# A change to a kernel

A Trainium2 kernel in Tile for eight cores. Each change is traced through the code before it is run; then its result is given, and at the end why.

## The inputs

The reference program's inputs, by name, type and shape, before any split over the cores:

~~~text
L0_attn_x: bfloat16 [1, 2048, 256]
L0_attn_w_qkv: bfloat16 [768, 256]
L0_attn_w_out: bfloat16 [256, 256]
L0_ffn_rg_w: bfloat16 [16, 256]
L0_ffn_ru_w: bfloat16 [16, 256]
L0_ffn_extra_scale: bfloat16 [16]
L0_ffn_extra_bias: bfloat16 [16]
L0_ffn_Wg: bfloat16 [16, 176, 256]
L0_ffn_Wu: bfloat16 [16, 176, 256]
L0_ffn_Wd: bfloat16 [16, 256, 176]
L0_ffn_Sg: bfloat16 [352, 256]
L0_ffn_Su: bfloat16 [352, 256]
L0_ffn_Sd: bfloat16 [256, 352]
L0_c: bfloat16 [1, 256]
L0_wmod: bfloat16 [256, 1536]
~~~

## The kernel

This version passes the check below. Lines that stand in the diff are not repeated here, as marked.

~~~python
# ... lines 1 to 5 stand in the diff
F32 = mybir.dt.float32
AF = mybir.ActivationFunctionType
ALU = mybir.AluOpType
AX = mybir.AxisListType
NEG = -1.0e30
def input_shard_spec():
    return {}
def _tables():
    qa = np.arange(64)[:, None]
    ka = np.arange(128)[None, :]
# ... lines 16 to 40 stand in the diff
    tab_np, small_np, exp_np = _tables()
# ... lines 42 to 308 stand in the diff
            nc.vector.tensor_tensor(
                out=on[:].rearrange("p (h d) -> p h d", h=16),
                in0=po3[:, :, 0:16],
                in1=rc[:].unsqueeze(2).to_broadcast([128, 16, 16]),
                op=ALU.mult,
            )
# ... lines 315 to 460 stand in the diff
~~~

## The check

Each version is built for the chip and then run in the instruction-level simulator with its race detector on. The run must end, and the outputs must be finite and agree with the reference within bounds. A version can fail by a data race, a semaphore race, a deadlock, NaN or inf, wrong values, a read of memory that it has not written, or a refusal by the build. The simulator fills memory that was never written with NaN and refuses most reads of bytes that still belong to an earlier tile. Tile gives a tile its slot at its first write; tiles of one tag take their slots in the order in which the code first writes them, while other ready work may be reordered; a deadlock over slots is found when the kernel is built.

## Change 1, to the kernel above

~~~diff
--- before.py
+++ after.py
@@ -1,5 +1,6 @@
 import numpy as np
 import ml_dtypes
+from contextlib import ExitStack
 from concourse import mybir
 import concourse.bass as bass
 BF = mybir.dt.bfloat16
@@ -16,25 +17,19 @@
     ok = (ka >= qa) & (ka <= qa + 64)
     std = np.where(ok, 0.0, NEG).astype(np.float32)
     first = np.where(ok & (ka >= 64), 0.0, NEG).astype(np.float32)
-    tab = np.zeros((8, 128, 512), np.float32)
+    tab = np.zeros((8, 128, 256), np.float32)
     for r in range(8):
         f = first if r == 0 else std
         tab[r, :, 0:128] = np.eye(128)
-        tab[r, :, 128:256] = np.concatenate([std, std], 0)
-        tab[r, :, 256:384] = np.concatenate([f, std], 0)
-        tab[r, :, 384:448] = std.T
-        tab[r, :, 448:512] = f.T
+        tab[r, :, 128:192] = std.T
+        tab[r, :, 192:256] = f.T
+    p = np.arange(128)
     small = np.zeros((128, 18), np.float32)
-    p = np.arange(128)
     small[:, 0] = (p % 32) < 16
-    small[:, 1] = np.where((p % 32) == 16, -1.0, 0.0)
+    small[:, 1] = (p % 32) >= 16
     small[:, 2:18] = np.arange(16)[None, :]
     exp16 = (np.arange(128)[None, :] // 8 == np.arange(16)[:, None]).astype(np.float32)
-    return (
-        tab.astype(ml_dtypes.bfloat16),
-        small,
-        exp16.astype(ml_dtypes.bfloat16),
-    )
+    return tab.astype(ml_dtypes.bfloat16), small, exp16.astype(ml_dtypes.bfloat16)
 def kernel(tc, ins, outs):
     nc = tc.nc
     x = ins["L0_attn_x"]
@@ -42,267 +37,252 @@
     tab = nc.inline_tensor(tab_np, name="c_tab")
     small = nc.inline_tensor(small_np, name="c_small")
     exp16 = nc.inline_tensor(exp_np, name="c_exp16")
-    from contextlib import ExitStack
     with ExitStack() as es:
         es.enter_context(nc.allow_non_contiguous_dma(reason="weights in reduced layouts"))
         cst = es.enter_context(tc.tile_pool(name="cst", bufs=1))
         wk = es.enter_context(tc.tile_pool(name="wk", bufs=3))
-        ps = es.enter_context(tc.tile_pool(name="ps", bufs=7, space=bass.MemoryType.PSUM))
-        psy = es.enter_context(tc.tile_pool(name="psy", bufs=1, space=bass.MemoryType.PSUM))
+        ps = es.enter_context(tc.tile_pool(name="ps", bufs=8, space=bass.MemoryType.PSUM))
         def bank(dt=F32):
             n = 512 if dt == F32 else 1024
             return ps.tile([128, n], dt, tag="b", name="b")
+        def ct(shape, dt, name):
+            return cst.tile(shape, dt, name=name)
         pid = nc.sync.partition_id()
-        xo = cst.tile([128, 2, 256], BF, name="xo")
+        xo = ct([128, 2, 256], BF, "xo")
         nc.sync.dma_start(out=xo[:], in_=x[0, bass.ds(pid * 256, 256), :].rearrange("(n p) d -> p n d", p=128))
-        xh = cst.tile([64, 256], BF, name="xh")
+        xh = ct([64, 256], BF, "xh")
         nc.sync.dma_start(out=xh[:], in_=x[0, bass.ds((pid * 256 + 1984) % 2048, 64), :])
-        ctab = cst.tile([128, 512], BF, name="ctab")
+        ctab = ct([128, 256], BF, "ctab")
         nc.sync.dma_start(out=ctab[:], in_=tab[bass.ds(pid, 1), :, :].rearrange("o p f -> (o p) f"))
-        cc = cst.tile([128, 2], BF, name="cc")
+        cc = ct([128, 2], BF, "cc")
         nc.scalar.dma_start(out=cc[:], in_=ins["L0_c"][0, :].rearrange("(k p) -> p k", p=128))
-        wmod = cst.tile([128, 2, 1536], BF, name="wmod")
-        nc.scalar.dma_start(out=wmod[:], in_=ins["L0_wmod"][:, :].rearrange("(k p) f -> p k f", p=128))
-        csm = cst.tile([128, 18], F32, name="csm")
-        nc.scalar.dma_start(out=csm[:], in_=small[:, :])
-        cex = cst.tile([16, 128], BF, name="cex")
-        nc.scalar.dma_start(out=cex[:], in_=exp16[:, :])
-        bias_sb = cst.tile([128, 16], BF, name="bias_sb")
-        nc.scalar.dma_start(out=bias_sb[:], in_=ins["L0_ffn_extra_bias"][:].unsqueeze(0).to_broadcast([128, 16]))
-        scale_sb = cst.tile([128, 16], BF, name="scale_sb")
-        nc.scalar.dma_start(out=scale_sb[:], in_=ins["L0_ffn_extra_scale"][:].unsqueeze(0).to_broadcast([128, 16]))
-        wqkv = cst.tile([128, 2, 768], BF, name="wqkv")
+        wm3 = ins["L0_wmod"][:, :].rearrange("(k p) f -> p k f", p=128)
+        wmod = ct([128, 2, 1536], BF, "wmod")
+        nc.scalar.dma_start(out=wmod[:, :, 0:512], in_=wm3[:, :, 0:512])
+        nc.scalar.preload_act_table_set("natural_log_exp_and_others")
+        csm = ct([128, 18], F32, "csm")
+        nc.gpsimd.dma_start(out=csm[:], in_=small[:, :])
+        cex = ct([16, 128], BF, "cex")
+        nc.gpsimd.dma_start(out=cex[:], in_=exp16[:, :])
+        bias_sb = ct([128, 16], BF, "bias_sb")
+        nc.gpsimd.dma_start(out=bias_sb[:], in_=ins["L0_ffn_extra_bias"][:].unsqueeze(0).to_broadcast([128, 16]))
+        scale_sb = ct([128, 16], BF, "scale_sb")
+        nc.gpsimd.dma_start(out=scale_sb[:], in_=ins["L0_ffn_extra_scale"][:].unsqueeze(0).to_broadcast([128, 16]))
+        wqkv = ct([128, 2, 768], BF, "wqkv")
         nc.sync.dma_start_transpose(out=wqkv[:], in_=ins["L0_attn_w_qkv"][:, :])
-        wo = cst.tile([128, 2, 256], BF, name="wo")
+        nc.sync.dma_start(out=wmod[:, :, 512:1536], in_=wm3[:, :, 512:1536])
+        wo = ct([128, 2, 256], BF, "wo")
         nc.sync.dma_start_transpose(out=wo[:], in_=ins["L0_attn_w_out"][:, :])
-        rg = cst.tile([128, 2, 16], BF, name="rg")
-        nc.sync.dma_start_transpose(out=rg[:], in_=ins["L0_ffn_rg_w"][:, :])
-        ru = cst.tile([128, 2, 16], BF, name="ru")
-        nc.sync.dma_start_transpose(out=ru[:], in_=ins["L0_ffn_ru_w"][:, :])
-        sg = cst.tile([128, 2, 352], BF, name="sg")
+        rgu = ct([128, 2, 2, 16], BF, "rgu")
+        nc.sync.dma_start_transpose(out=rgu[:, 0], in_=ins["L0_ffn_rg_w"][:, :])
+        nc.sync.dma_start_transpose(out=rgu[:, 1], in_=ins["L0_ffn_ru_w"][:, :])
+        sg = ct([128, 2, 352], BF, "sg")
         nc.sync.dma_start_transpose(out=sg[:], in_=ins["L0_ffn_Sg"][:, :])
-        su = cst.tile([128, 2, 352], BF, name="su")
+        su = ct([128, 2, 352], BF, "su")
         nc.sync.dma_start_transpose(out=su[:], in_=ins["L0_ffn_Su"][:, :])
-        wgT = cst.tile([128, 2, 2816], BF, name="wgT")
+        wgT = ct([128, 2, 2816], BF, "wgT")
         nc.sync.dma_start_transpose(out=wgT[:], in_=ins["L0_ffn_Wg"][:, :, :].rearrange("e i h -> (e i) h"))
-        wuT = cst.tile([128, 2, 2816], BF, name="wuT")
+        wuT = ct([128, 2, 2816], BF, "wuT")
         nc.sync.dma_start_transpose(out=wuT[:], in_=ins["L0_ffn_Wu"][:, :, :].rearrange("e i h -> (e i) h"))
-        sd = cst.tile([128, 3, 256], BF, name="sd")
+        sd = ct([128, 3, 256], BF, "sd")
         for k, c0 in enumerate((0, 128, 224)):
             nc.sync.dma_start_transpose(out=sd[:, k : k + 1, :], in_=ins["L0_ffn_Sd"][:, c0 : c0 + 128])
-        wd = cst.tile([128, 256, 22], BF, name="wd")
-        for q in range(8):
-            nc.sync.dma_start(out=wd[q:128:8, :, :], in_=ins["L0_ffn_Wd"][:, :, 22 * q : 22 * q + 22])
+        wd = [ct([128, 128, 22], BF, f"wd{hh}") for hh in range(2)]
+        for hh in range(2):
+            for q in range(8):
+                nc.sync.dma_start(
+                    out=wd[hh][q:128:8, :, :], in_=ins["L0_ffn_Wd"][:, 128 * hh : 128 * hh + 128, 22 * q : 22 * q + 22]
+                )
         ident = ctab[:, 0:128]
-        maskA = [ctab[:, 256:384], ctab[:, 128:256]]
-        maskT = ctab[:, 384:448]
-        maskT0 = ctab[:, 448:512]
-        colmask = csm[:, 0:1]
-        negcol = csm[:, 1:2]
+        maskT = ctab[:, 128:192]
+        maskT0 = ctab[:, 192:256]
+        even = csm[:, 0:1]
+        odd = csm[:, 1:2]
         iota = csm[:, 2:18]
-        epsc = cst.tile([128, 1], F32, name="epsc")
+        epsc = ct([128, 1], F32, "epsc")
         nc.vector.memset(epsc[:], 1e-5)
-        th = cst.tile([128, 2], F32, name="th")
+        mv = ct([128, 3, 2], F32, "mv")
+        nc.vector.memset(mv[:], 1.0)
+        warm = ct([128, 512], BF, "warm")
+        nc.vector.memset(warm[:], 0.0)
+        va = ct([128, 4, 16, 17], BF, "va")
+        nc.gpsimd.memset(va[:], 1.0)
+        pw = bank()
+        for _ in range(10):
+            nc.tensor.matmul(pw[:], lhsT=warm[:, 0:128], rhs=warm[:], start=True, stop=True)
+        th = ct([128, 2], F32, "th")
         nc.scalar.activation(out=th[:], in_=cc[:], func=AF.Exp, scale=-1.0)
-        s2 = cst.tile([128, 2], F32, name="s2")
+        s2 = ct([128, 2], F32, "s2")
         nc.vector.tensor_scalar(out=s2[:], in0=th[:], scalar1=1.0, scalar2=None, op0=ALU.add)
         nc.vector.reciprocal(out=s2[:], in_=s2[:])
-        sc = cst.tile([128, 2], BF, name="sc")
+        sc = ct([128, 2], BF, "sc")
         nc.vector.tensor_tensor(out=sc[:], in0=s2[:], in1=cc[:], op=ALU.mult)
-        scb = cst.tile([128, 2, 128], BF, name="scb")
-        nc.vector.tensor_copy(out=scb[:], in_=sc[:].unsqueeze(2).to_broadcast([128, 2, 128]))
-        pm = bank()
-        for n, j in enumerate((0, 1, 3, 4)):
-            for k in range(2):
-                for kk in range(2):
+        scb = ct([128, 2, 128], BF, "scb")
+        nc.gpsimd.tensor_copy(out=scb[:], in_=sc[:].unsqueeze(2).to_broadcast([128, 2, 128]))
+        def mod_cols(js, name):
+            pm = bank()
+            for n, j in enumerate(js):
+                for k in range(2):
+                    for kk in range(2):
+                        nc.tensor.matmul(
+                            pm[:, 2 * n + k : 2 * n + k + 1],
+                            lhsT=wmod[:, kk, 256 * j + 128 * k : 256 * j + 128 * k + 128],
+                            rhs=sc[:, kk : kk + 1],
+                            start=(kk == 0),
+                            stop=(kk == 1),
+                        )
+            m = ct([128, 4], F32, name)
+            nc.vector.tensor_copy(out=m[:, 0:2], in_=pm[:, 0:2])
+            nc.vector.tensor_scalar(out=m[:, 2:4], in0=pm[:, 2:4], scalar1=1.0, scalar2=None, op0=ALU.add)
+            return m
+        modA = mod_cols((0, 1), "modA")
+        st = ct([128, 3, 6], F32, "st")
+        rs = ct([128, 3], F32, "rs")
+        lnv = ct([128, 3], F32, "lnv")
+        srcs = [(xo[:, 0, :], 128), (xo[:, 1, :], 128), (xh[:], 64)]
+        for n, (s_, np_) in enumerate(srcs):
+            nc.vector.bn_stats(out=st[:np_, n, :], in_=s_)
+        for n, (s_, np_) in enumerate(srcs):
+            nc.vector.bn_aggr(out=mv[:np_, n, :], in_=st[:np_, n, :])
+        nc.scalar.activation(out=lnv[:], in_=mv[:, :, 1], func=AF.Ln, bias=epsc[:])
+        nc.scalar.activation(out=rs[:], in_=lnv[:], func=AF.Exp, scale=-0.5)
+        xn = ct([128, 3, 256], BF, "xn")
+        for n, (s_, np_) in enumerate(srcs):
+            nc.vector.tensor_scalar(
+                out=xn[:np_, n, :], in0=s_, scalar1=mv[:np_, n, 0:1], scalar2=rs[:np_, n : n + 1], op0=ALU.subtract, op1=ALU.mult
+            )
+        hT = ct([128, 2, 320], BF, "hT")
+        for k in range(2):
+            ptr = bank(BF)
+            for n in (0, 1):
+                nc.tensor.transpose(out=ptr[:, 64 + 128 * n : 192 + 128 * n], in_=xn[:, n, 128 * k : 128 * k + 128], identity=ident)
+            nc.tensor.transpose(out=ptr[:, 0:64], in_=xn[0:64, 2, 128 * k : 128 * k + 128], identity=ident[0:64, 0:64])
+            if k == 0:
+                nc.vector.tensor_scalar(
+                    out=hT[:, k, :], in0=ptr[:, 0:320], scalar1=modA[:, 2 + k : 3 + k], scalar2=modA[:, k : k + 1], op0=ALU.mult, op1=ALU.add
+                )
+            else:
+                nc.scalar.activation(
+                    out=hT[:, k, :], in_=ptr[:, 0:320], func=AF.Identity, scale=modA[:, 2 + k : 3 + k], bias=modA[:, k : k + 1]
+                )
+        kT = ct([128, 2, 320], BF, "kT")
+        qP = ct([128, 2, 2, 256], BF, "qP")
+        pq = bank()
+        for m in range(2):
+            for k in range(2):
+                nc.tensor.matmul(
+                    pq[:, 256 * m : 256 * m + 256],
+                    lhsT=wqkv[:, k, 128 * m : 128 * m + 128],
+                    rhs=hT[:, k, 64:320],
+                    start=(k == 0),
+                    stop=(k == 1),
+                )
+        pq3 = pq[:].rearrange("p (m t) -> p m t", m=2)
+        nc.scalar.activation(out=qP[:, :, 0, :], in_=pq3, func=AF.Copy, scale=even)
+        nc.vector.tensor_scalar(out=qP[:, :, 1, :], in0=pq3, scalar1=odd, scalar2=None, op0=ALU.mult)
+        for m in range(2):
+            pk = bank()
+            for k in range(2):
+                nc.tensor.matmul(
+                    pk[:, 0:320], lhsT=wqkv[:, k, 256 + 128 * m : 384 + 128 * m], rhs=hT[:, k, :], start=(k == 0), stop=(k == 1)
+                )
+            if m == 0:
+                nc.scalar.copy(out=kT[:, m, :], in_=pk[:, 0:320])
+            else:
+                nc.vector.tensor_copy(out=kT[:, m, :], in_=pk[:, 0:320])
+        pTs = []
+        for cp in range(2):
+            pT = ct([128, 4, 2, 2, 2, 64], BF, f"pT{cp}")
+            pTs.append(pT)
+            pbs = [bank() for _ in range(4)]
+            for g in range(4):
+                pb4 = pbs[g][:].rearrange("p (n q) -> p n q", n=8)
+                if cp == 0:
+                    for s, mk in ((0, maskT0), (1, maskT)):
+                        nc.tensor.matmul(
+                            pb4[:, 4 * s : 4 * s + 4],
+                            lhsT=ident,
+                            rhs=mk.unsqueeze(1).to_broadcast([128, 4, 64]),
+                            start=(s == 0),
+                            stop=False,
+                            skip_group_check=True,
+                        )
+                else:
                     nc.tensor.matmul(
-                        pm[:, 2 * n + k : 2 * n + k + 1],
-                        lhsT=wmod[:, kk, 256 * j + 128 * k : 256 * j + 128 * k + 128],
-                        rhs=sc[:, kk : kk + 1],
-                        start=(kk == 0),
-                        stop=(kk == 1),
+                        pb4, lhsT=ident, rhs=maskT.unsqueeze(1).to_broadcast([128, 8, 64]), start=True, stop=False, skip_group_check=True
                     )
-        mod = cst.tile([128, 8], F32, name="mod")
-        nc.vector.tensor_copy(out=mod[:], in_=pm[:, 0:8])
-        nc.vector.tensor_scalar(out=mod[:, 2:4], in0=pm[:, 2:4], scalar1=1.0, scalar2=None, op0=ALU.add)
-        nc.vector.tensor_scalar(out=mod[:, 6:8], in0=pm[:, 6:8], scalar1=1.0, scalar2=None, op0=ALU.add)
+            for s in range(2):
+                c = 2 * cp + s
+                for m in range(2):
+                    for g in range(4):
+                        pb5 = pbs[g][:].rearrange("p (s m a q) -> p s m a q", s=2, m=2, a=2)
+                        nc.tensor.matmul(
+                            pb5[:, s, m],
+                            lhsT=kT[32 * g : 32 * g + 32, m, 64 * c : 64 * c + 128],
+                            rhs=qP[32 * g : 32 * g + 32, m, :, 64 * c : 64 * c + 64],
+                            start=False,
+                            stop=(m == 1 and s == 1),
+                            skip_group_check=True,
+                        )
+            for g in range(4):
+                nc.scalar.activation(out=pT[:, g].rearrange("p s m a q -> p (s m a q)"), in_=pbs[g][:], func=AF.Exp, scale=0.25)
+            if cp == 0:
+                for vp in range(2):
+                    pv = bank()
+                    for s in range(2):
+                        c = 2 * vp + s
+                        for k in range(2):
+                            nc.tensor.matmul(
+                                pv[:, 256 * s : 256 * s + 256],
+                                lhsT=hT[:, k, 64 * c : 64 * c + 128],
+                                rhs=wqkv[:, k, 512:768],
+                                start=(k == 0),
+                                stop=(k == 1),
+                            )
+                    nc.vector.tensor_copy(
+                        out=va[:, 2 * vp : 2 * vp + 2, :, 0:16], in_=pv[:].rearrange("p (s h d) -> p s h d", s=2, h=16)
+                    )
         pg = bank()
         for n, j in enumerate((2, 5)):
             for kk in range(2):
                 nc.tensor.matmul(
-                    pg[:, 256 * n : 256 * n + 256],
-                    lhsT=scb[:, kk, :],
-                    rhs=wmod[:, kk, 256 * j : 256 * j + 256],
-                    start=(kk == 0),
-                    stop=(kk == 1),
-                )
-        sgn = cst.tile([128, 512], F32, name="sgn")
-        nc.vector.tensor_scalar(out=sgn[:], in0=pg[:], scalar1=0.0, scalar2=2.0, op0=ALU.is_ge, op1=ALU.mult)
-        mag = cst.tile([128, 512], F32, name="mag")
-        nc.scalar.activation(out=mag[:], in_=pg[:], func=AF.Abs)
-        nc.vector.tensor_scalar(out=mag[:], in0=mag[:], scalar1=0.25, scalar2=None, op0=ALU.max)
-        gab = cst.tile([128, 512], F32, name="gab")
-        nc.vector.scalar_tensor_tensor(out=gab[:], in0=sgn[:], scalar=-1.0, in1=mag[:], op0=ALU.add, op1=ALU.mult)
-        def layernorm(src, out, np_):
-            st = wk.tile([128, 6], F32, tag="st", name="st")
-            mv = wk.tile([128, 2], F32, tag="mv", name="mv")
-            rs = wk.tile([128, 1], F32, tag="rs", name="rs")
-            nc.vector.bn_stats(out=st[:np_, :], in_=src)
-            nc.vector.bn_aggr(out=mv[:np_, :], in_=st[:np_, :])
-            ln = wk.tile([128, 1], F32, tag="ln", name="ln")
-            nc.scalar.activation(out=ln[:np_, :], in_=mv[:np_, 1:2], func=AF.Ln, bias=epsc[:np_, :])
-            nc.scalar.activation(out=rs[:np_, :], in_=ln[:np_, :], func=AF.Exp, scale=-0.5)
-            nc.vector.tensor_scalar(out=out, in0=src, scalar1=mv[:np_, 0:1], scalar2=rs[:np_, :], op0=ALU.subtract, op1=ALU.mult)
-        xn = cst.tile([128, 2, 256], BF, name="xn")
-        xnh = cst.tile([64, 256], BF, name="xnh")
-        layernorm(xh[:], xnh[:], 64)
-        for n in range(2):
-            layernorm(xo[:, n, :], xn[:, n, :], 128)
-        hT = cst.tile([128, 2, 320], BF, name="hT")
-        ptr = bank(BF)
-        ptr3 = ptr[:, 0:640].rearrange("p (k t) -> p k t", k=2)
-        for k in range(2):
-            nc.tensor.transpose(out=ptr3[:, k, 0:64], in_=xnh[:, 128 * k : 128 * k + 128], identity=ident[0:64, 0:64])
-            for n in range(2):
-                nc.tensor.transpose(out=ptr3[:, k, 64 + 128 * n : 192 + 128 * n], in_=xn[:, n, 128 * k : 128 * k + 128], identity=ident)
-        for k in range(2):
-            nc.vector.tensor_scalar(
-                out=hT[:, k, :], in0=ptr3[:, k, :], scalar1=mod[:, 2 + k : 3 + k], scalar2=mod[:, k : k + 1], op0=ALU.mult, op1=ALU.add
-            )
-        def head_cols(k, off, m):
-            a = wqkv[:, k, off + 64 * m : off + 64 * m + 64]
-            return a
-        qT = cst.tile([128, 4, 256], BF, name="qT")
-        kT = cst.tile([128, 4, 320], BF, name="kT")
-        wpad = cst.tile([128, 2, 2, 16, 32], BF, name="wpad")
-        nc.gpsimd.memset(wpad[:, 0], 0.0)
-        nc.gpsimd.memset(wpad[:, 1], 0.0)
-        for k in range(2):
-            nc.gpsimd.tensor_copy(
-                out=wpad[:, k, :, :, 0:16], in_=wqkv[:, k, 0:512].rearrange("p (a h d) -> p a h d", a=2, h=16)
-            )
-        for mp in range(2):
-            pq = bank()
-            for m in (2 * mp, 2 * mp + 1):
-                for k in range(2):
-                    nc.tensor.matmul(
-                        pq[:, 256 * (m % 2) : 256 * (m % 2) + 256],
-                        lhsT=wpad[:, k, 0, 4 * m : 4 * m + 4, :].rearrange("p h d -> p (h d)"),
-                        rhs=hT[:, k, 64:320],
-                        start=(k == 0),
-                        stop=(k == 1),
-                    )
-            nc.scalar.copy(out=qT[:, 2 * mp : 2 * mp + 2, :].rearrange("p m t -> p (m t)"), in_=pq[:])
-        for m in range(4):
-            pk = bank()
-            for k in range(2):
-                nc.tensor.matmul(
-                    pk[:, 0:320],
-                    lhsT=wpad[:, k, 1, 4 * m : 4 * m + 4, :].rearrange("p h d -> p (h d)"),
-                    rhs=hT[:, k, :],
-                    start=(k == 0),
-                    stop=(k == 1),
-                )
-            nc.scalar.activation(out=kT[:, m, :], in_=pk[:, 0:320], func=AF.Identity, bias=negcol)
-        va = cst.tile([128, 4, 16, 17], BF, name="va")
-        nc.gpsimd.memset(va[:], 1.0)
+                    pg[:, 256 * n : 256 * n + 256], lhsT=scb[:, kk, :], rhs=wmod[:, kk, 256 * j : 256 * j + 256], start=(kk == 0), stop=(kk == 1)
+                )
+        gsb = ct([128, 512], F32, "gsb")
+        nc.vector.tensor_copy(out=gsb[:], in_=pg[:])
+        sgn = ct([128, 512], F32, "sgn")
+        nc.gpsimd.tensor_scalar(out=sgn[:], in0=gsb[:], scalar1=0.0, scalar2=2.0, op0=ALU.is_ge, op1=ALU.mult)
+        ngs = ct([128, 512], F32, "ngs")
+        nc.gpsimd.tensor_scalar(out=ngs[:], in0=gsb[:], scalar1=-1.0, scalar2=0.25, op0=ALU.mult, op1=ALU.max)
+        mag = ct([128, 512], F32, "mag")
+        nc.gpsimd.tensor_tensor(out=mag[:], in0=ngs[:], in1=gsb[:], op=ALU.max)
+        gab = ct([128, 512], F32, "gab")
+        nc.gpsimd.tensor_scalar(out=sgn[:], in0=sgn[:], scalar1=-1.0, scalar2=None, op0=ALU.add)
+        nc.gpsimd.tensor_tensor(out=gab[:], in0=sgn[:], in1=mag[:], op=ALU.mult)
+        woG = ct([128, 2, 256], BF, "woG")
+        nc.gpsimd.tensor_tensor(out=woG[:], in0=wo[:], in1=gab[:, 0:256].unsqueeze(1).to_broadcast([128, 2, 256]), op=ALU.mult)
+        modB = mod_cols((3, 4), "modB")
+        x2 = ct([128, 2, 256], F32, "x2")
+        oT = ct([128, 2, 256], BF, "oT")
+        gT = ct([128, 2, 256], BF, "gT")
+        paos = []
         for cp in range(2):
-            pv = bank()
-            for s in range(2):
-                c = 2 * cp + s
-                for k in range(2):
-                    nc.tensor.matmul(
-                        pv[:, 256 * s : 256 * s + 256],
-                        lhsT=hT[:, k, 64 * c : 64 * c + 128],
-                        rhs=wqkv[:, k, 512:768],
-                        start=(k == 0),
-                        stop=(k == 1),
-                    )
-                nc.vector.tensor_copy(
-                    out=va[:, c, :, 0:16], in_=pv[:, 256 * s : 256 * s + 256].rearrange("p (h d) -> p h d", h=16)
-                )
-        x2 = cst.tile([128, 2, 256], F32, name="x2")
-        qB = cst.tile([128, 4, 256], BF, name="qB")
-        npad = cst.tile([128, 2, 4, 4, 32], BF, name="npad")
-        nc.gpsimd.memset(npad[:], 0.0)
-        oT = cst.tile([128, 2, 256], BF, name="oT")
-        for cp in range(2):
-            for j in range(4):
-                pa = bank()
-                pa3 = pa[:].rearrange("p (m k) -> p m k", m=4)
-                nc.tensor.matmul(
-                    pa3, lhsT=ident, rhs=maskA[cp].unsqueeze(1).to_broadcast([128, 4, 128]), start=True, stop=False, skip_group_check=True
-                )
-                for m in range(4):
-                    for s in range(2):
-                        c = 2 * cp + s
-                        nc.tensor.matmul(
-                            pa3[64 * s : 64 * s + 64, m, :],
-                            lhsT=qT[32 * j : 32 * j + 16, m, 64 * c : 64 * c + 64],
-                            rhs=kT[32 * j : 32 * j + 16, m, 64 * c : 64 * c + 128],
-                            start=False,
-                            stop=(m == 3 and s == 1),
-                            skip_group_check=True,
-                        )
-                nc.vector.tensor_reduce(out=npad[:, cp, :, j, 16:17], in_=pa3, axis=AX.X, op=ALU.max)
-            pt = bank()
-            for m in range(4):
-                nc.tensor.matmul(
-                    pt[:, 128 * m : 128 * m + 128],
-                    lhsT=npad[:, cp, m, :, :].rearrange("p j d -> p (j d)"),
-                    rhs=ident,
-                    start=True,
-                    stop=True,
-                )
-            nc.vector.tensor_tensor(
-                out=qB[:, :, 128 * cp : 128 * cp + 128],
-                in0=pt[:].rearrange("p (m t) -> p m t", m=4),
-                in1=qT[:, :, 128 * cp : 128 * cp + 128],
-                op=ALU.add,
-            )
-            pT = wk.tile([128, 4, 2, 4, 64], BF, tag="pT", bufs=2, name="pT")
-            for j in range(4):
-                pb = bank()
-                pb4 = pb[:].rearrange("p (s m q) -> p s m q", s=2, m=4)
-                if cp == 0:
-                    for s, mk in ((0, maskT0), (1, maskT)):
-                        nc.tensor.matmul(
-                            pb4[:, s], lhsT=ident, rhs=mk.unsqueeze(1).to_broadcast([128, 4, 64]), start=(s == 0), stop=False, skip_group_check=True
-                        )
-                else:
-                    nc.tensor.matmul(
-                        pb[:].rearrange("p (n q) -> p n q", n=8),
-                        lhsT=ident,
-                        rhs=maskT.unsqueeze(1).to_broadcast([128, 8, 64]),
-                        start=True,
-                        stop=False,
-                        skip_group_check=True,
-                    )
-                for m in range(4):
-                    for s in range(2):
-                        c = 2 * cp + s
-                        nc.tensor.matmul(
-                            pb4[:, s, m, :],
-                            lhsT=kT[32 * j : 32 * j + 32, m, 64 * c : 64 * c + 128],
-                            rhs=qB[32 * j : 32 * j + 32, m, 64 * c : 64 * c + 64],
-                            start=False,
-                            stop=(m == 3 and s == 1),
-                            skip_group_check=True,
-                        )
-                nc.scalar.activation(out=pT[:, j].rearrange("p s m q -> p (s m q)"), in_=pb[:], func=AF.Exp, scale=0.25)
             po = bank()
             po3 = po[:, 0:272].rearrange("p (h d) -> p h d", h=16)
-            for s in range(2):
-                c = 2 * cp + s
-                for h in range(16):
-                    nc.tensor.matmul(
-                        po3[64 * s : 64 * s + 64, h, :],
-                        lhsT=pT[:, h % 4, s, h // 4, :],
-                        rhs=va[:, c, h, :],
-                        start=True,
-                        stop=True,
-                        skip_group_check=True,
-                    )
+            for g in range(4):
+                for m in range(2):
+                    for a in range(2):
+                        h = 8 * m + 2 * g + a
+                        for s in range(2):
+                            c = 2 * cp + s
+                            nc.tensor.matmul(
+                                po3[64 * s : 64 * s + 64, h, :],
+                                lhsT=pTs[cp][:, g, s, m, a, :],
+                                rhs=va[:, c, h, :],
+                                start=True,
+                                stop=True,
+                                skip_group_check=True,
+                            )
             rc = wk.tile([128, 16], F32, tag="rc", name="rc")
             nc.vector.reciprocal(out=rc[:], in_=po3[:, :, 16])
             on = wk.tile([128, 256], BF, tag="on", name="on")
@@ -315,146 +295,160 @@
             pot = bank(BF)
             for k in range(2):
                 nc.tensor.transpose(out=pot[:, 128 * k : 128 * k + 128], in_=on[:, 128 * k : 128 * k + 128], identity=ident)
-            nc.scalar.copy(out=oT[:, :, 128 * cp : 128 * cp + 128], in_=pot[:, 0:256].rearrange("p (k t) -> p k t", k=2))
+            nc.vector.tensor_copy(out=oT[:, :, 128 * cp : 128 * cp + 128], in_=pot[:, 0:256].rearrange("p (k t) -> p k t", k=2))
             pao = bank()
-            for k in range(2):
-                nc.tensor.matmul(
-                    pao[:, 0:256], lhsT=oT[:, k, 128 * cp : 128 * cp + 128], rhs=wo[:, k, :], start=(k == 0), stop=(k == 1)
-                )
-            nc.vector.tensor_tensor(out=x2[:, cp, :], in0=pao[:, 0:256], in1=gab[:, 0:256], op=ALU.mult)
-            nc.gpsimd.tensor_tensor(out=x2[:, cp, :], in0=x2[:, cp, :], in1=xo[:, cp, :], op=ALU.add)
-        yn = cst.tile([128, 2, 256], BF, name="yn")
-        gT = cst.tile([128, 2, 256], BF, name="gT")
+            nc.tensor.matmul(pao[:, 0:256], lhsT=ident, rhs=xo[:, cp, :], start=True, stop=False)
+            for k in range(2):
+                nc.tensor.matmul(pao[:, 0:256], lhsT=oT[:, k, 128 * cp : 128 * cp + 128], rhs=woG[:, k, :], start=False, stop=(k == 1))
+            st2 = wk.tile([128, 6], F32, tag="st2", name="st2")
+            mv2 = wk.tile([128, 2], F32, tag="mv2", name="mv2")
+            l2 = wk.tile([128, 1], F32, tag="l2", name="l2")
+            r2_ = wk.tile([128, 1], F32, tag="r2_", name="r2_")
+            nc.vector.bn_stats(out=st2[:], in_=pao[:, 0:256])
+            nc.vector.bn_aggr(out=mv2[:], in_=st2[:])
+            nc.scalar.activation(out=l2[:], in_=mv2[:, 1:2], func=AF.Ln, bias=epsc[:])
+            nc.scalar.activation(out=r2_[:], in_=l2[:], func=AF.Exp, scale=-0.5)
+            yn = wk.tile([128, 256], BF, tag="yn", name="yn")
+            nc.vector.tensor_scalar(
+                out=yn[:], in0=pao[:, 0:256], scalar1=mv2[:, 0:1], scalar2=r2_[:], op0=ALU.subtract, op1=ALU.mult
+            )
+            nc.scalar.copy(out=x2[:, cp, :], in_=pao[:, 0:256])
+            p2 = bank(BF)
+            for k in range(2):
+                nc.tensor.transpose(out=p2[:, 128 * k : 128 * k + 128], in_=yn[:, 128 * k : 128 * k + 128], identity=ident)
+            nc.vector.tensor_scalar(
+                out=gT[:, 0, 128 * cp : 128 * cp + 128], in0=p2[:, 0:128], scalar1=modB[:, 2:3], scalar2=modB[:, 0:1], op0=ALU.mult, op1=ALU.add
+            )
+            nc.scalar.activation(
+                out=gT[:, 1, 128 * cp : 128 * cp + 128], in_=p2[:, 128:256], func=AF.Identity, scale=modB[:, 3:4], bias=modB[:, 1:2]
+            )
+        pr = bank()
+        pr4 = pr[:, 0:64].rearrange("p (n a e) -> p n a e", n=2, a=2)
         for n in range(2):
-            layernorm(x2[:, n, :], yn[:, n, :], 128)
-            p2 = bank(BF)
-            for k in range(2):
-                nc.tensor.transpose(out=p2[:, 128 * k : 128 * k + 128], in_=yn[:, n, 128 * k : 128 * k + 128], identity=ident)
-            for k in range(2):
-                nc.vector.tensor_scalar(
-                    out=gT[:, k, 128 * n : 128 * n + 128],
-                    in0=p2[:, 128 * k : 128 * k + 128],
-                    scalar1=mod[:, 6 + k : 7 + k],
-                    scalar2=mod[:, 4 + k : 5 + k],
-                    op0=ALU.mult,
-                    op1=ALU.add,
-                )
-        pr = bank()
-        pr3 = pr[:, 0:64].rearrange("p (n e) -> p n e", n=2)
-        for n in range(2):
-            for a, w in enumerate((rg, ru)):
-                for k in range(2):
-                    nc.tensor.matmul(
-                        pr3[:, n, 16 * a : 16 * a + 16], lhsT=gT[:, k, 128 * n : 128 * n + 128], rhs=w[:, k, :], start=(k == 0), stop=(k == 1)
-                    )
-        rt = cst.tile([128, 2, 16], F32, name="rt")
-        nc.scalar.activation(out=rt[:], in_=pr3[:, :, 0:16], func=AF.Exp, scale=-1.0)
+            for k in range(2):
+                nc.tensor.matmul(pr4[:, n], lhsT=gT[:, k, 128 * n : 128 * n + 128], rhs=rgu[:, :, k, :], start=(k == 0), stop=(k == 1))
+        rt = ct([128, 2, 16], F32, "rt")
+        nc.scalar.activation(out=rt[:], in_=pr4[:, :, 0, :], func=AF.Exp, scale=-1.0)
+        gs = ct([128, 2, 16], F32, "gs")
+        nc.vector.tensor_copy(out=gs[:], in_=pr4[:, :, 0, :])
+        ug = ct([128, 2, 16], F32, "ug")
+        nc.vector.tensor_tensor(out=ug[:], in0=pr4[:, :, 1, :], in1=gs[:], op=ALU.mult)
         nc.vector.tensor_scalar(out=rt[:], in0=rt[:], scalar1=1.0, scalar2=None, op0=ALU.add)
         nc.vector.reciprocal(out=rt[:], in_=rt[:])
-        r1 = cst.tile([128, 2, 16], F32, name="r1")
-        nc.vector.tensor_tensor(out=r1[:], in0=rt[:], in1=pr3[:, :, 0:16], op=ALU.mult)
-        r2 = cst.tile([128, 2, 16], F32, name="r2")
-        nc.vector.tensor_tensor(out=r2[:], in0=r1[:], in1=pr3[:, :, 16:32], op=ALU.mult)
-        r3 = cst.tile([128, 2, 16], F32, name="r3")
+        r2 = ct([128, 2, 16], F32, "r2")
+        nc.vector.tensor_tensor(out=r2[:], in0=rt[:], in1=ug[:], op=ALU.mult)
+        rm = ct([128, 2], F32, "rm")
+        nc.vector.tensor_reduce(out=rm[:], in_=r2[:], axis=AX.X, op=ALU.max, apply_absolute_value=True, negate=True)
+        r3 = ct([128, 2, 16], F32, "r3")
         nc.vector.scalar_tensor_tensor(out=r3[:], in0=r2[:], scalar=-1.0, in1=r2[:], op0=ALU.mult, op1=ALU.max)
-        rm = cst.tile([128, 2], F32, name="rm")
-        nc.vector.tensor_reduce(out=rm[:], in_=r3[:], axis=AX.X, op=ALU.max)
-        r4 = cst.tile([128, 2, 16], F32, name="r4")
-        nc.vector.tensor_tensor(out=r4[:], in0=r3[:], in1=rm[:].unsqueeze(2).to_broadcast([128, 2, 16]), op=ALU.subtract)
-        r5 = cst.tile([128, 2, 16], F32, name="r5")
-        nc.scalar.activation(out=r5[:], in_=r4[:], func=AF.Exp)
-        rsum = cst.tile([128, 2], F32, name="rsum")
-        nc.vector.tensor_reduce(out=rsum[:], in_=r5[:], axis=AX.X, op=ALU.add)
-        rinv = cst.tile([128, 2], F32, name="rinv")
-        nc.vector.reciprocal(out=rinv[:], in_=rsum[:])
-        prob = cst.tile([128, 2, 16], F32, name="prob")
-        nc.vector.tensor_tensor(out=prob[:], in0=r5[:], in1=rinv[:].unsqueeze(2).to_broadcast([128, 2, 16]), op=ALU.mult)
-        bia = cst.tile([128, 2, 16], F32, name="bia")
-        nc.vector.tensor_tensor(out=bia[:], in0=prob[:], in1=bias_sb[:].unsqueeze(1).to_broadcast([128, 2, 16]), op=ALU.add)
-        og = cst.tile([128, 2, 16], F32, name="og")
-        nc.gpsimd.tensor_tensor(out=og[:], in0=prob[:], in1=scale_sb[:].unsqueeze(1).to_broadcast([128, 2, 16]), op=ALU.mult)
-        msk = cst.tile([128, 2, 16], F32, name="msk")
-        idxf = cst.tile([128, 2, 8], F32, name="idxf")
+        r5 = ct([128, 2, 16], F32, "r5")
+        rsum = ct([128, 2], F32, "rsum")
         for n in range(2):
-            mx = wk.tile([128, 8], F32, tag="mx", name="mx")
-            ix = wk.tile([128, 8], mybir.dt.uint32, tag="ix", name="ix")
-            nc.vector.max(out=mx[:], in_=bia[:, n, :])
-            nc.vector.max_index(out=ix[:], in_max=mx[:], in_values=bia[:, n, :])
-            nc.vector.tensor_copy(out=idxf[:, n, :], in_=ix[:])
-            for k in range(4):
-                if k == 0:
-                    nc.vector.tensor_scalar(out=msk[:, n, :], in0=iota, scalar1=idxf[:, n, 0:1], scalar2=None, op0=ALU.is_equal)
-                else:
-                    nc.vector.scalar_tensor_tensor(
-                        out=msk[:, n, :], in0=iota, scalar=idxf[:, n, k : k + 1], in1=msk[:, n, :], op0=ALU.is_equal, op1=ALU.add
-                    )
-        cf = cst.tile([128, 2, 16], BF, name="cf")
-        nc.vector.scalar_tensor_tensor(out=cf[:], in0=og[:], scalar=1.0, in1=msk[:], op0=ALU.add, op1=ALU.mult)
-        pc = bank(BF)
-        for n in range(2):
-            nc.tensor.transpose(out=pc[0:16, 128 * n : 128 * n + 128], in_=cf[:, n, :], identity=ident)
-        cT = cst.tile([16, 256], BF, name="cT")
-        nc.vector.tensor_copy(out=cT[:], in_=pc[0:16, 0:256])
-        pe_ = bank()
-        nc.tensor.matmul(pe_[:, 0:256], lhsT=cex[:], rhs=cT[:], start=True, stop=True)
-        cE = cst.tile([128, 2, 256], BF, name="cE")
-        nc.vector.tensor_copy(out=cE[:], in_=pe_[:, 0:256].unsqueeze(1).to_broadcast([128, 2, 256]))
-        py = psy.tile([128, 512], F32, name="py")
-        nmm = [0, 0]
-        total = 22 + 3
-        def down(n, lhsT, rhs):
-            nc.tensor.matmul(
-                py[:, 256 * n : 256 * n + 256], lhsT=lhsT, rhs=rhs, start=(nmm[0] == 0), stop=(nmm[0] == 2 * total - 1), skip_group_check=True
-            )
-            nmm[0] += 1
-        h_sh = cst.tile([128, 3, 256], BF, name="h_sh")
+            nc.scalar.activation(out=r5[:, n, :], in_=r3[:, n, :], func=AF.Exp, bias=rm[:, n : n + 1], accum_out=rsum[:, n : n + 1])
+        nc.scalar.preload_act_table_set("silu_and_others")
         widths = ((0, 128), (128, 96), (224, 128))
+        hS = ct([128, 3, 256], BF, "hS")
         for k3, (c0, w) in enumerate(widths):
             pg1 = bank()
-            for a, wt in enumerate((sg, su)):
-                for k in range(2):
-                    nc.tensor.matmul(
-                        pg1[0:w, 256 * a : 256 * a + 256], lhsT=wt[:, k, c0 : c0 + w], rhs=gT[:, k, :], start=(k == 0), stop=(k == 1)
-                    )
+            for n in range(2):
+                for a, wt in enumerate((sg, su)):
+                    for k in range(2):
+                        nc.tensor.matmul(
+                            pg1[0:w, 256 * a + 128 * n : 256 * a + 128 * n + 128],
+                            lhsT=wt[:, k, c0 : c0 + w],
+                            rhs=gT[:, k, 128 * n : 128 * n + 128],
+                            start=(k == 0),
+                            stop=(k == 1),
+                        )
             ssh = wk.tile([128, 256], BF, tag="ssh", name="ssh")
             nc.scalar.activation(out=ssh[0:w, :], in_=pg1[0:w, 0:256], func=AF.Silu)
-            nc.vector.tensor_tensor(out=h_sh[0:w, k3, :], in0=pg1[0:w, 256:512], in1=ssh[0:w, :], op=ALU.mult)
-        for k3, (c0, w) in enumerate(widths):
-            for n in range(2):
-                down(n, h_sh[0:w, k3, 128 * n : 128 * n + 128], sd[0:w, k3, :])
+            nc.vector.tensor_tensor(out=hS[0:w, k3, :], in0=pg1[0:w, 256:512], in1=ssh[0:w, :], op=ALU.mult)
         wg4 = wgT[:].rearrange("p k (r c) -> p k c r", c=22)
         wu4 = wuT[:].rearrange("p k (r c) -> p k c r", c=22)
-        for pr_ in range(11):
+        hE = ct([128, 22, 256], BF, "hE")
+        cE = ct([128, 2, 256], BF, "cE")
+        def gate_up(pp):
             pgt = bank()
             put = bank()
             for pt_, w4 in ((pgt, wg4), (put, wu4)):
                 for s in range(2):
                     for k in range(2):
                         nc.tensor.matmul(
-                            pt_[:, 256 * s : 256 * s + 256], lhsT=w4[:, k, 2 * pr_ + s], rhs=gT[:, k, :], start=(k == 0), stop=(k == 1)
+                            pt_[:, 256 * s : 256 * s + 256], lhsT=w4[:, k, 2 * pp + s], rhs=gT[:, k, :], start=(k == 0), stop=(k == 1)
                         )
             sl = wk.tile([128, 512], BF, tag="sl", name="sl")
             nc.scalar.activation(out=sl[:], in_=pgt[:], func=AF.Silu)
-            t1 = wk.tile([128, 512], BF, tag="t1", name="t1")
-            nc.vector.tensor_tensor(out=t1[:], in0=put[:], in1=sl[:], op=ALU.mult)
-            hh = wk.tile([128, 512], BF, tag="hh", name="hh")
-            nc.vector.tensor_tensor(out=hh[:], in0=t1[:], in1=cE[:].rearrange("p s t -> p (s t)"), op=ALU.mult)
-            for s in range(2):
-                for n in range(2):
-                    down(n, hh[:, 256 * s + 128 * n : 256 * s + 128 * n + 128], wd[:, :, 2 * pr_ + s])
-        ob = cst.tile([128, 2, 256], BF, name="ob")
+            nc.vector.tensor_tensor(out=hE[:, 2 * pp : 2 * pp + 2, :].rearrange("p s t -> p (s t)"), in0=put[:], in1=sl[:], op=ALU.mult)
+        def weigh(pp):
+            v = hE[:, 2 * pp : 2 * pp + 2, :]
+            nc.vector.tensor_tensor(out=v, in0=v, in1=cE[:], op=ALU.mult)
+        for pp in range(3):
+            gate_up(pp)
+        rinv = ct([128, 2], F32, "rinv")
+        nc.vector.reciprocal(out=rinv[:], in_=rsum[:])
+        prob = ct([128, 2, 16], F32, "prob")
+        nc.vector.tensor_tensor(out=prob[:], in0=r5[:], in1=rinv[:].unsqueeze(2).to_broadcast([128, 2, 16]), op=ALU.mult)
+        bia = ct([128, 2, 16], F32, "bia")
+        nc.vector.tensor_tensor(out=bia[:], in0=prob[:], in1=bias_sb[:].unsqueeze(1).to_broadcast([128, 2, 16]), op=ALU.add)
+        og = ct([128, 2, 16], F32, "og")
+        nc.gpsimd.tensor_tensor(out=og[:], in0=prob[:], in1=scale_sb[:].unsqueeze(1).to_broadcast([128, 2, 16]), op=ALU.mult)
+        nc.gpsimd.tensor_scalar(out=og[:], in0=og[:], scalar1=1.0, scalar2=None, op0=ALU.add)
+        mx = ct([128, 2, 8], F32, "mx")
+        ix = ct([128, 2, 8], mybir.dt.uint32, "ix")
+        idxf = ct([128, 2, 8], F32, "idxf")
         for n in range(2):
-            tt = wk.tile([128, 256], F32, tag="tt", name="tt")
-            nc.vector.tensor_tensor(out=tt[:], in0=py[:, 256 * n : 256 * n + 256], in1=gab[:, 256:512], op=ALU.mult)
-            nc.vector.tensor_tensor(out=ob[:, n, :], in0=tt[:], in1=x2[:, n, :], op=ALU.add)
-        every = cst.tile([128, 8, 512], BF, name="every")
-        with tc.collective(replica_groups=[list(range(8))], shared_outs=[every[:]], sems=1) as ccx:
-            (recv,) = ccx.sems
-            inc = ccx.remote_dma_broadcast_einops(
-                every[:], ob[:].rearrange("p n d -> p (n d)"), remote_sem=recv, repeat="R p f -> S p R f"
-            )
-            ccx.wait_inc(recv, inc, acquire=[every[:]])
+            nc.vector.max(out=mx[:, n, :], in_=bia[:, n, :])
+            nc.vector.max_index(out=ix[:, n, :], in_max=mx[:, n, :], in_values=bia[:, n, :])
+        nc.vector.tensor_copy(out=idxf[:], in_=ix[:])
+        eq = ct([128, 2, 16, 4], F32, "eq")
         for n in range(2):
-            nc.sync.dma_start(
-                out=outs[0][0].rearrange("(r n p) d -> n p r d", r=8, p=128)[n], in_=every[:].rearrange("p r (n d) -> n p r d", n=2)[n]
-            )
+            nc.vector.tensor_tensor(
+                out=eq[:, n],
+                in0=iota.unsqueeze(2).to_broadcast([128, 16, 4]),
+                in1=idxf[:, n, 0:4].unsqueeze(1).to_broadcast([128, 16, 4]),
+                op=ALU.is_equal,
+            )
+        msk = ct([128, 2, 16], F32, "msk")
+        nc.vector.tensor_reduce(out=msk[:], in_=eq[:], axis=AX.X, op=ALU.add)
+        cf = ct([128, 2, 16], BF, "cf")
+        nc.vector.tensor_tensor(out=cf[:], in0=og[:], in1=msk[:], op=ALU.mult)
+        pc = bank(BF)
+        for n in range(2):
+            nc.tensor.transpose(out=pc[0:16, 128 * n : 128 * n + 128], in_=cf[:, n, :], identity=ident)
+        cT = ct([16, 256], BF, "cT")
+        nc.vector.tensor_copy(out=cT[:], in_=pc[0:16, 0:256])
+        pe_ = bank()
+        nc.tensor.matmul(pe_[:, 0:256], lhsT=cex[:], rhs=cT[:], start=True, stop=True)
+        nc.vector.tensor_copy(out=cE[:], in_=pe_[:, 0:256].unsqueeze(1).to_broadcast([128, 2, 256]))
+        for pp in range(3):
+            weigh(pp)
+        for pp in range(3, 11):
+            gate_up(pp)
+            weigh(pp)
+        ob = [ct([128, 256], BF, f"ob{n}") for n in range(2)]
+        for hh, n in ((0, 0), (0, 1), (1, 0), (1, 1)):
+            py = bank()
+            for k3, (c0, w) in enumerate(widths):
+                nc.tensor.matmul(
+                    py[:, 0:128],
+                    lhsT=hS[0:w, k3, 128 * n : 128 * n + 128],
+                    rhs=sd[0:w, k3, 128 * hh : 128 * hh + 128],
+                    start=(k3 == 0),
+                    stop=False,
+                )
+            for c in range(22):
+                nc.tensor.matmul(py[:, 0:128], lhsT=hE[:, c, 128 * n : 128 * n + 128], rhs=wd[hh][:, :, c], start=False, stop=(c == 21))
+            tt = wk.tile([128, 128], F32, tag="tt", name="tt")
+            nc.vector.tensor_tensor(out=tt[:], in0=py[:, 0:128], in1=gab[:, 256 + 128 * hh : 384 + 128 * hh], op=ALU.mult)
+            nc.vector.tensor_tensor(
+                out=ob[n][:, 128 * hh : 128 * hh + 128], in0=tt[:], in1=x2[:, n, 128 * hh : 128 * hh + 128], op=ALU.add
+            )
+        every = [ct([128, 8, 256], BF, f"every{n}") for n in range(2)]
+        o4 = outs[0][0].rearrange("(r n p) d -> n p r d", r=8, p=128)
+        with tc.collective(replica_groups=[list(range(8))], shared_outs=[e[:] for e in every], sems=2) as ccx:
+            incs = [
+                ccx.remote_dma_broadcast_einops(every[n][:], ob[n][:], remote_sem=ccx.sems[n], repeat="R p f -> S p R f") for n in range(2)
+            ]
+            for n in range(2):
+                ccx.wait_inc(ccx.sems[n], incs[n], acquire=[every[n][:]])
+                nc.sync.dma_start(out=o4[n], in_=every[n][:])
~~~

### Trace

1. Hunks in order.
 - Import of `ExitStack` moves to the top. `_tables`: `tab` shrinks to 256 columns (identity, `std.T`, `f.T`), `small[:, 1]` becomes an odd-half mask.
 - Setup: `ps` goes to 8 banks and `psy` goes away; loads are re-queued, `wmod` arrives in two parts, `rg`/`ru` become `rgu`, `wd` two halves; `mv`, `warm`, `va` are filled early.
 - Front: `mod_cols`, layernorm over three column groups, `qP` with masked copies, `kT` at two blocks, scores in four banks, no row maximum.
 - Middle: gates on GpSimd, `woG`, residual through the PE, second layernorm from PSUM.
 - End: router, shared and routed FFN with `hS`/`hE`, four `py` banks, `every` split in two with two semaphores and the output DMAs inside the collective.

2. Tables and names. `p = np.arange(128)` now stands before its uses. `ctab` is [128, 256] and `tab[bass.ds(pid, 1)]` gives [1,128,256]; slices 0:128, 128:192 and 192:256 match. `even` and `odd` are columns 0 and 1, `iota` 2:18. No use of `maskA`, `negcol`, `rg` or `mod` remains. `paos` is empty and unused.

3. Are the re-queued loads complete before use? `wmod[:, :, 0:512]` serves `mod_cols((0, 1))`, whose top column is 256+128+128=512. Columns 512:1536 come on the sync queue and serve j=2..5, top 1536. `rgu[:, 0]` and `rgu[:, 1]` are [128,2,16] views, the second 64 bytes in, which keeps the 32-byte alignment; all DMA transposes issue from sync. `wd[hh][q:128:8]` takes 16 experts × 128 × 22, q=0..7 covering every partition; hh=0 and 1 cover all 256 output columns. The GpSimd loads neither cast nor transpose.

4. Unwritten bytes in layernorm: `lnv` reads `mv[:, :, 1]` on 128 partitions, but the halo fills 64. `nc.vector.memset(mv[:], 1.0)` covers partitions 64..127 of group 2. `st` is read only at `[:np_, n, :]`, and the transposes take `xn[0:64, 2, ...]` for the halo. In `ptr`, columns 0:64, 64:192 and 192:320 are written and 0:320 is read. `warm` is zeroed before the ten matmuls; `pw` has no reader, so its slot follows its writers.

5. Modulation. For n=0, j=0 columns 0 and 1; for n=1, columns 2 and 3. Each column runs kk=0 start, kk=1 stop, so a later start clears bits of a finished group only. `modA[:, 2+k]` is 1+scale and `modA[:, k]` shift, on feature partitions of block k. `modB` is read the same way with `3:4` and `1:2` for k=1.

6. Head layout. Block m holds features 128m..128m+127, so partition group g holds heads 8m+2g and 8m+2g+1. `even` keeps the first 16 of 32 in `qP[:, :, 0]`, `odd` the others. Contracting all 32 rows of `kT` therefore gives one head per `a`. At m=1, g=3, a=1: h = 8+6+1 = 15. The consumer says `h = 8 * m + 2 * g + a`, in agreement. `scale=even` on an ACTIVATE is a [128,1] pointer operand, which the engine takes; the Vector side uses `odd` in the same form. Both read `pq`'s bank, and Tile serialises two engines on one bank of one tensor.

7. Score accumulation. For cp=0, s=0 the mask matmul has start=True and writes n=0..3 (columns 0:256), clearing the bank's bits. s=1 has start=False onto columns 256:512, whose bits are clear, so it overwrites; the Trainium skill's PSUM page states that rule. Then `pb5[:, s, m]` adds 128 columns at (s,m): 0, 128, 256, 384, all bits now set. For cp=1 one mask covers all 512.
 Could row tiles meet in one bank? Consecutive matmuls vary g, and each row group 32g writes only `pbs[g]`. The PSUM page names different row tiles in one bank as the hazard; here each has its own. Last tokens: c=3 gives `kT` 192:320 and `qP` 192:256, in bounds.

8. Softmax without a maximum. Masked entries are about -1e30·0.25, giving exp 0. Each query keeps at least its own key, since ka=qa+64 satisfies both masks, so column 16 of `po3` is positive unless every kept exponent underflows. Overflow would need a scaled score above about 88; inputs are layernormed then modulated. The weights' size is not printed, so this stays a small residual risk.

9. Context. `pTs[cp][:, g, s, m, a, :]` is [128,64], output partitions 64s..64s+63. Each (h,s) is a single start/stop matmul on its own columns, and clearing bits leaves earlier data. The two s are column tiles on disjoint quadrants. `va` was set to 1.0 before columns 0:16 are overwritten, so column 16 sums the weights. vp=1 covers c=2,3 before `po` reads them.

10. Gates. `ngs` = max(-g, 0.25), `mag` = max(ngs, g) = max(|g|, 0.25); `sgn` becomes 2·(g≥0) − 1. All GpSimd operands are SBUF because `gsb` copies `pg` out. `gab` is equal on all partitions, since `scb` repeats `sc` over lhsT columns, so multiplying `wo`'s free axis is the output-column gate. `pao` = identity·x (start) + two products; `x2` copies it. `bn_stats` takes PSUM as its single tensor input.

11. Router. `pr4[:, n]` is [128,2,16] and rhs `rgu[:, :, k, :]` matches it. `ug` has one PSUM input and `gs` in SBUF. `rm` is −max|r2|, a bias for Exp of |r2|; `accum_out` gives each n's sum. `eq[:, n]` is 16×4, summed over 4 to the top-four mask. (prob·scale+1)·msk equals the former product. Outputs of the reductions are F32, so no low-precision complaint arises.

12. FFN order. `hS` blocks (0,128), (128,96), (224,128) match `sd` rows; all four 128-column parts of `pg1` are written before Silu reads. `gate_up(0..2)` fills `hE` 0..5 without `cE`; `cE` is written, then `weigh(0..2)`; trips 3..10 do both, last writing rows 20 and 21. Each `py` runs 3+22 matmuls with start only at k3=0, stop at c=21, in a bank of its own, read at 0:128 only.

13. Slots. Eight PSUM banks. Around scores: four `pbs`, two `pv`, then four more need earlier ones back. Each first `pbs[g]` leaves through Exp, each `pv` through a copy after the early `va` memset; neither waits on a later bank. Three `gate_up` calls take six and release by Silu and multiply, before `pc` and `pe_`. `wk` tags: `sl` has 11 tiles over 3 slots, each freed by the next Vector multiply; `tt` four, freed by the add. No cycle. The large growths (`hE` 11264, `pT` 8192 bytes) are offset by dropped `wpad`, `npad` and `qB`; the sum lies far below the limit.

14. Collective. `every[n]` is [128,8,256] and `ob[n]` [128,256], so R=8 matches `"R p f -> S p R f"`. The two broadcasts use `sems[0]` and `sems[1]`, so neither wait can be met by the other. `wait_inc(..., acquire=[every[n][:]])` precedes the DMA reading that tile; `o4[n]` is [128,8,256]. Both broadcasts are issued before either wait, so no core waits for either count before sending. How the builder treats a plain DMA inside this block, the Trainium skill does not say.

15. Forecast: no fault follows from the printed lines. The riskiest new access is the output DMA inside the collective reading `every[n]`, closed by `ccx.wait_inc(ccx.sems[n], incs[n], acquire=[every[n][:]])`. Next come the unshifted exponent and the pointer scale on Copy. A pass is expected.

Verdict before the run: it passes the check (chance of passing: 80 in 100).

### Result

The version was refused by the build.

~~~text
AssertionError: tensor_tensor on nc.gpsimd: max with in0 dt.float32, in1 dt.float32 and out dt.float32 has no Pool-engine datapath: with a floating-point out the Pool engine runs only pow, or add, subtract and mult on floating-point inputs (neuron-cc: NCC_IBIR766 "the Pool engine only supports pow/add/subtract/mult for float TensorTensor", or NCC_IXCG966 / NCC_IXCG083 when in0 is a 32- or 64-bit integer); use nc.vector.tensor_tensor
~~~

## Trying a fix

The message refuses a `tensor_tensor` on `nc.gpsimd` with `max`, both inputs and the output float32: for a float output the Pool engine runs only pow, or add, subtract and mult. The one printed line of that form is `nc.gpsimd.tensor_tensor(out=mag[:], in0=ngs[:], in1=gsb[:], op=ALU.max)`; `ngs`, `gsb` and `mag` are all F32. The change set it off by moving the gate arithmetic to GpSimd and replacing the ScalarE `AF.Abs` by this two-input maximum. Step 10 checked the memory of the operands, not the operation. The other GpSimd `tensor_tensor` calls, for `gab`, `woG` and `og`, use `mult`. The `sgn` and `ngs` calls, with `is_ge` and `max`, are `tensor_scalar` and were built before the refusal. The maximum needs an engine that has it; Vector does, with the formula and the other gate work unchanged.

~~~diff
--- before.py
+++ after.py
@@ -256,5 +256,5 @@
         nc.gpsimd.tensor_scalar(out=ngs[:], in0=gsb[:], scalar1=-1.0, scalar2=0.25, op0=ALU.mult, op1=ALU.max)
         mag = ct([128, 512], F32, "mag")
-        nc.gpsimd.tensor_tensor(out=mag[:], in0=ngs[:], in1=gsb[:], op=ALU.max)
+        nc.vector.tensor_tensor(out=mag[:], in0=ngs[:], in1=gsb[:], op=ALU.max)
         gab = ct([128, 512], F32, "gab")
         nc.gpsimd.tensor_scalar(out=sgn[:], in0=sgn[:], scalar1=-1.0, scalar2=None, op0=ALU.add)
~~~

The maximum now runs on Vector, as the message advises, and both inputs lie in SBUF from partition 0. Tile adds the waits from `ngs` to `mag` and from `mag` to the GpSimd product `gab`. No tile, bank or value changes, and no cycle arises, since `ngs` needs only `gsb`. The remaining risk is a fault that the refusal hid further down: the `tensor_reduce` with absolute value and negation, the PSUM slots, or the collective with its two semaphores and output DMAs. Chance of passing: 77 in 100.

The patched version passed the check.

The pass confirms that the `max` was the only refusal and that the remaining GpSimd gate lines build; the patched version was not run on a chip. The patch cures the fault with the same arithmetic. It gives up one instruction of the gate work moved to GpSimd and adds a hand-over to Vector and back. Another place to mend is `AF.Abs` on the Scalar engine, then `max` with the constant 0.25.

## Why change 1 failed

The message supplies the deciding rule: with a floating-point output, Pool's two-tensor form has no `max`, though Vector's does. Before the change no such instruction existed. The magnitude came from `AF.Abs` on the Scalar engine and a Vector `tensor_scalar` with `max` against 0.25. A maximum against a constant in `tensor_scalar` is another form, and the patched version passes with it on GpSimd, in the line that writes `ngs`.

On a chip. The build refuses this version, so no program exists and nothing reaches a chip.

The trace in hindsight. The forecast of a pass in step 15 was wrong, and the gap lies in step 10. It checks the sign and magnitude arithmetic, then reads "All GpSimd operands are SBUF because `gsb` copies `pg` out". It tested memory and values but not whether Pool has each two-tensor op. Someone who knew the message's rule could have refused the line with `op=ALU.max` before the run.

Step 13 is also off on space. `pT` is no growth: the removed tile was 4096 bytes with `bufs=2`, the same 8192. The removed `wpad`, `npad` and `qB` total 8192, and `hh` and `t1` another 6144, against 11264 for `hE`.

Step 14 treats the waits as if they stood in the order of execution. By default `wait_inc` executes nothing and holds no engine; this core's later accesses to `every[n]` wait for the count. Its conclusion about the sends still stands, and so does the order before the output DMA.

To carry over. When elementwise work moves to the Pool engine, check each two-tensor instruction's op against its dtypes, not only that its operands lie in SBUF: by the message, a float output allows only pow, or add, subtract and mult on float inputs, so `max` of two float tensors is refused.
